# A change to a kernel

A Trainium2 kernel in raw Bass. Each change is traced through the code before it is run; then its result is given, and at the end why.

## The inputs

The reference program's inputs, by name, type and shape:

~~~text
x: float32 [8, 256, 512]
ctx_2048: float32 [8, 256, 512]
g_xattn: float32 [1]
g_ffn: float32 [1]
L0_xattn_time_decay: float32 [512]
L0_xattn_time_first: float32 [512]
L0_ffn_Wg: float32 [512, 4]
L0_ffn_bg: float32 [4]
L0_ffn_W1: float32 [4, 512, 2048]
L0_ffn_W2: float32 [4, 2048, 512]
~~~

## The kernel

This version passes the check below. Parts that the changes do not touch are left out, as marked.

~~~python
from contextlib import ExitStack
import math
import numpy as np
import concourse.bass as bass
from concourse import mybir
P = 128
BATCH, SEQ, D = 8, 256, 512
N = BATCH * SEQ
E, H, TOPK = 4, 2048, 2
CAP = N // E
TT = N // P
CT = D // P
HT = H // P
ST = CAP // P
SPT = SEQ // P
GROUPS = (1, 2, 2, 2, 1)
NG = len(GROUPS)
FIRST = tuple(SPT * sum(GROUPS[:g]) for g in range(NG + 1))
UNITS = NG * CT
UN = 2 * SEQ
RING = 8
SHIFT = 7.5
DIGIT = 3
LANES = 1 << DIGIT
ROUNDS = 10
Q = P // (E * LANES)
HB = 4
WARM = 12
FAR = 10000.0
EPS = 1e-5
START = 4
U_LEAST = -62.0
ALU = mybir.AluOpType
ACT = mybir.ActivationFunctionType
AX = mybir.AxisListType
# ... lines 36 to 40 left out
RMAX = bass.bass_isa.ReduceOp.max
C_ID, C_TRI, C_GRP, C_IOTA, C_TOK, C_TIE, C_RESET, C_ONE, C_LANE = 0, 128, 256, 384, 512, 528, 544, 672, 680
C_ALL = C_LANE + ROUNDS
def shift(r):
    return DIGIT * (ROUNDS - 1 - r)
def tiles_of(g):
    return range(FIRST[g], FIRST[g + 1])
def runs(a, b):
    cuts = [a] + [t for t in range(a + 1, b) if t % RING == 0] + [b]
    return list(zip(cuts[:-1], cuts[1:]))
def group_of(tile):
    return max(g for g in range(NG) if FIRST[g] <= tile)
def stats_in(step):
    if step < 0:
        return [t for g in range(2) for t in tiles_of(g)]
    found = []
    for g in range(2, NG):
        last = CT * (g - 1)
        for k, t in enumerate(tiles_of(g)):
            if last - len(tiles_of(g)) + 1 + k == step:
                found.append(t)
    return found
def moments_in(step):
    return [g for g in range(1, NG) if CT * (g - 1) == step]
def rows_in(step):
    if step < 0:
        return list(tiles_of(0))
    g = step // CT + 1
    if g >= NG:
        return []
    tiles = list(tiles_of(g))
    half = (len(tiles) + 1) // 2
    at = step % CT - (1 if g > 1 else 0)
    return tiles[half * at:half * (at + 1)] if 0 <= at < 2 else []
def rows_out(step):
    g = step // CT - 1
    if g < 0:
        return []
    k = step % CT
    tiles = tiles_of(g)
    return [tiles[k]] if k < len(tiles) else []
def constant_table():
# ... lines 83 to 86 left out
    t[:, C_ONE:C_ONE + LANES] = np.tile(np.eye(LANES), (P // LANES, 1))
# ... lines 88 to 94 left out
def program(nc, x, ctx_in, g_xattn, g_ffn, time_decay, time_first, wg, bg, w1, w2, consts, out):
    xn2_table = nc.dram_tensor("xn2_table", (N, D), F32, kind="Internal").ap()
# ... lines 97 to 104 left out
    with stack:
        def sb(name, shape, dt=F32):
            return stack.enter_context(nc.sbuf_tensor(name, shape, dt))
        def sem(name):
            return stack.enter_context(nc.semaphore(name))
# ... lines 110 to 119 left out
        wg_raw = sb("wg_raw", [P, CT, E])
        wg_mean = sb("wg_mean", [P, E])
        bg_b = sb("bg_b", [P, E])
        gates = sb("gates", [P, 2])
        tgate = sb("tgate", [P, 2])
        td = sb("td", [P, 2, CT])
        chan = sb("chan", [P, 7, CT])
        r2_all = sb("r2_all", [P, TT])
        def part(home, at, dims, dt=F32):
            cols = math.prod(dims)
            words = cols * (2 if dt in (F16, BF16) else 4) // 4
            v = home[:, at[0]:at[0] + words]
            at[0] += words
            v = v if dt == F32 else v.bitcast(dt)
            if len(dims) == 2:
                return v.rearrange("p (a b) -> p a b", a=dims[0])
            if len(dims) == 3:
                return v.rearrange("p (a b c) -> p a b c", a=dims[0], b=dims[1])
            return v
        x_sb = rows[:, :].rearrange("p (t d) -> p t d", t=TT)
        w2_raw = rows[:, :].rearrange("p (t d) -> p t d", t=HT)
        at = [0]
        c_sb = part(early, at, (RING, D))
        ek = part(early, at, (RING, D))
        assert at[0] <= 8 * 1024
        at = [0]
        w1_hi = part(early, at, (CT, H), F16)
        w1_lo = part(early, at, (CT, H), F16)
        assert at[0] <= 8 * 1024
        at = [0]
        mv = part(arena, at, (RING, D))
        decay = part(arena, at, (CT, 2 * UN))
        den = part(arena, at, (2, UN))
        num = part(arena, at, (2, UN))
        rden = part(arena, at, (2, UN))
        y_a = part(arena, at, (2, UN))
        x1t = part(arena, at, (2, CT, UN))
        xn2 = part(arena, at, (RING, D))
        state = part(arena, at, (2, 2 * UN + 8))
        assert at[0] <= 23 * 1024
        at = [0]
        prob_x = part(arena, at, (TT // Q, P))
        scratch = part(arena, at, (TT // Q * P,), BF16)
        beats = part(arena, at, (TT, E * E))
        ties = part(arena, at, (TT, E * E))
        tot = part(arena, at, (2 * E * TT,))
        inc = part(arena, at, (2 * E * TT,))
        pre = part(arena, at, (2 * E * TT,))
        at = [0]
        w2_hi = part(arena, at, (HT, D), F16)
        w2_lo = part(arena, at, (HT, D), F16)
        h_hi = part(arena, at, (HT, CAP), F16)
        h_lo = part(arena, at, (HT, CAP), F16)
        tok = part(arena, at, (ST, D))
        tok_hi = part(arena, at, (CT, CAP), F16)
        tok_lo = part(arena, at, (CT, CAP), F16)
        h_f = part(arena, at, (HB, CAP))
        y_c = part(arena, at, (2, D))
        assert at[0] <= 23 * 1024
        spent = h_f[:, :, :].rearrange("p a c -> p (a c)").bitcast(BF16).rearrange("p (a c) -> p a c", a=2)
        hot = part(arena, at, (TT, P), F16)
        assert at[0] <= 24 * 1024
        bn1 = sb("bn1", [P, TT, 6])
        mv1 = sb("mv1", [P, TT, 2])
        var1 = sb("var1", [P, TT])
        r1 = sb("r1", [P, TT])
        nb1 = sb("nb1", [P, TT])
        sum2 = sb("sum2", [P, TT])
        neg2 = sb("neg2", [P, TT])
        sq2 = sb("sq2", [P, TT])
        var2 = sb("var2", [P, TT])
        square = sb("square", [P, D], BF16)
        bn2 = sb("bn2", [P, SPT * GROUPS[-1], 6])
        mv2 = sb("mv2", [P, SPT * GROUPS[-1], 2])
        mhalf = sb("mhalf", [P, TT])
        lg = sb("lg", [P, TT, E])
        assigned = sb("assigned", [P, TT, E])
        lmax = sb("lmax", [P, TT])
        psum_r = sb("psum_r", [P, TT])
        prob = sb("prob", [P, TT, E])
        pex = sb("pex", [P, TT, E])
        cand = sb("cand", [P, 2], I32)
        base = sb("base", [P, 2], I32)
        nxt = sb("nxt", [P, 2], I32)
        digit = sb("digit", [P, 2], I32)
        cnt = sb("cnt", [P, 2])
        spot = sb("spot", [P, LANES], F16)
        reached = sb("reached", [P, LANES])
        steps_up = sb("steps_up", [P, 2])
        group16 = sb("group16", [P, P], F16)
        kept = sb("kept", [P, 2, ST])
        flags = sb("flags", [P, 2, E, TT], BF16)
        pos = sb("pos", [P, 2, E, TT])
        posi = sb("posi", [P, E, TT], I32)
        slot_a = sb("slot_a", [P, E, TT], I32)
        slot_b = sb("slot_b", [P, E, TT], I32)
        in_a = sb("in_a", [P, E, TT, ST], F16)
        put = sb("put", [P, E, TT, ST * 4], F16)
        vals = sb("vals", [P, E, TT, 4], F16)
        rest = sb("rest", [P, E, TT])
        idx = sb("idx", [P, E, ST], U32)
        plist = sb("plist", [P, E, ST])
        wmax = sb("wmax", [P, 2, 4])
        wtop = sb("wtop", [P, 2])
        wall = sb("wall", [P, 2])
        wpow = sb("wpow", [P, 2])
        down = sb("down", [P, 2])
        up = sb("up", [P, 2])
        yscale = sb("yscale", [P, ST])
        ps = stack.enter_context(nc.psum_tensor("ps", [P, 8, 512], F32))
        PX, PR, PL = 4, [5, 6], 7
        PC, PW, PF, PG, PI = 7, 4, 5, 6, 4
        PH, PY, PT, PT0 = [0, 1, 6, 7], [2, 3], [4, 5], [2, 3, 4, 5]
        s_cst = sem("constants_landed")
        s_td = sem("channel_scalars_landed")
        s_wg = sem("router_landed")
        s_x = [sem(f"x_landed_{k}") for k in range(SPT + NG - 1)]
        s_c = [sem(f"ctx_landed_{k}") for k in range(NG + 1)]
        s_x1st = [sem(f"x1_stored_{g}") for g in range(NG)]
        s_xn2st = [sem(f"xn2_stored_{g}") for g in range(NG)]
        s_w1 = sem("w1_landed")
        s_w2 = sem("w2_landed")
        setup_d = sem("setup_dve")
        setup_a = sem("setup_act")
        setup_p = sem("setup_pe")
        s_decay = sem("decay_ready")
        s_mhalf = sem("mhalf_ready")
        s_bn1 = sem("bn1_done")
        s_mv1 = sem("moments1_ready")
        s_var1 = sem("var1_done")
        s_r1 = sem("r1_ready")
        s_nb = sem("shift1_ready")
        s_ek = sem("ek_rows_ready")
        s_m = sem("m_rows_ready")
        s_kv = sem("m_and_ek_transposed")
        s_xt = sem("x_transposed")
        s_scan = sem("state_scanned")
        s_fix = sem("state_starts_set")
        s_den = sem("den_ready")
        s_num = sem("num_ready")
        s_ln = sem("ln_done")
        s_r = sem("rden_ready")
        s_y = sem("y_ready")
        s_x1t = sem("x1t_ready")
        s_row = sem("x1_rows_in_psum")
        s_lgt = sem("logits_in_psum")
        s_x1 = sem("x1_rows_ready")
        s_neg2 = sem("neg2_done")
        s_sq2 = sem("squares_summed")
        s_bn2 = sem("bn2_done")
        s_mv2 = sem("moments2_ready")
        s_var2 = sem("var2_done")
        s_r2 = sem("r2_ready")
        s_xn2 = sem("xn2_ready")
        b_dve = sem("stage_b_dve")
        b_exp = sem("exp_done")
        b_shift = sem("shifted_ready")
        b_rsum = sem("softmax_sum_ready")
        b_wide = sem("wide_probs_ready")
        b_lanes = sem("lanes_filled")
        b_cand = sem("cand_ready")
        b_cnt = sem("count_ready")
        b_spot = sem("counts_placed")
        b_reached = sem("lanes_reached")
        b_lane_n = sem("lanes_counted")
        b_digit = sem("digit_ready")
        b_base = sem("base_ready")
        b_next = sem("next_base_ready")
        b_thr = sem("threshold_ready")
        b_thrall = sem("threshold_everywhere")
        b_p = sem("list_weights_steps")
        b_flags = sem("flags_ready")
        b_prefix = sem("prefix_ready")
        b_hot = sem("hot_ready")
        b_hotused = sem("hot_used")
        b_taken = sem("list_taken")
        c_tok = [sem(f"tokens_landed_{k}") for k in range(ST)]
        c_tokt = sem("tokens_transposed")
        c_tokhi = sem("token_hi_ready")
        c_toklo = sem("token_lo_ready")
        c_wtop = sem("weight_top_ready")
        c_wmaxed = sem("weight_chunks_reduced")
        c_wall = sem("weight_top_shared")
        c_topt = sem("weight_top_transposed")
        c_w2sum = sem("w2_magnitudes_summed")
        c_wpow = sem("weight_power_ready")
        c_wpow2 = sem("weight_power_bounded")
        c_wpow3 = sem("weight_power_inverted")
        c_down = sem("weight_scale_ready")
        c_w1hi = sem("w1_hi_ready")
        c_w1lo = sem("w1_lo_ready")
        c_w2hi = sem("w2_hi_ready")
        c_w2lo = sem("w2_lo_ready")
        c_h = sem("h_in_psum")
        c_gelu = sem("gelu_ready")
        c_hhi = sem("h_hi_ready")
        c_hlo = sem("h_lo_ready")
        c_y = sem("y_in_psum")
        c_yscs = sem("yscale_steps")
        c_yout = sem("y_rows_ready")
        c_add = [sem("rows_added_0"), sem("rows_added_1")]
        def start(eng, *sems):
            for x in sems:
                eng.sem_inc(x, START)
        passed = {name: sem(f"passed_{name}") for name in ("pe", "act", "pool", "dve")}
        def hold(eng, name):
            eng.sem_inc(passed[name], 1)
        def pair(u, first, last):
            both = ps[:, 2 * (u % 2):2 * (u % 2) + 2, :].rearrange("p b s -> p (b s)")
            return both[:, first:last]
        def length(u):
            return GROUPS[u // CT] * SEQ
        def starts(ap, u):
            return ap.rearrange("p (b s) -> p b s", s=SEQ)[:, :, 0:1]
        block = stack.enter_context(nc.Block())
        @block.sync
        def _(sp):
            def rows_of(v, first, last):
                return v[:, first:last, :]
            for t in range(SPT):
                sp.dma_start(x_sb[:, t:t + 1, :], rows_of(x_v, t, t + 1)).then_inc(s_x[t], 16)
            sp.dma_start(cst[:, :], consts).then_inc(s_cst, 16)
            sp.dma_start(c_sb[:, 0:SPT, :], rows_of(c_v, 0, SPT)).then_inc(s_c[0], 16)
            for g in range(1, NG):
                a, b = FIRST[g], FIRST[g + 1]
                sp.dma_start(x_sb[:, a:b, :], rows_of(x_v, a, b)).then_inc(s_x[SPT + g - 1], 16)
                if g == 1:
                    sp.dma_start(c_sb[:, a:b, :], rows_of(c_v, a, b)).then_inc(s_c[1], 16)
                    sp.dma_start(wg_raw[:, :, :], wg.rearrange("(k p) e -> p k e", p=P)).then_inc(s_wg, 16)
                    sp.dma_start(bg_b[:, :], bg.partition_broadcast(P)).then_inc(s_wg, 16)
                if g == 2:
                    sp.dma_start(c_sb[:, a:RING, :], rows_of(c_v, a, RING)).then_inc(s_c[2], 16)
            start(sp, s_w1, s_w2)
            sp.wait_ge(s_m, FIRST[3] - RING)
            sp.dma_start(c_sb[:, 0:FIRST[3] - RING, :], rows_of(c_v, RING, FIRST[3])).then_inc(s_c[3], 16)
            sp.wait_ge(s_m, FIRST[4] - RING)
            sp.dma_start(c_sb[:, FIRST[3] - RING:FIRST[4] - RING, :], rows_of(c_v, FIRST[3], FIRST[4])).then_inc(s_c[4], 16)
            sp.wait_ge(s_m, FIRST[5] - RING)
            sp.dma_start(c_sb[:, FIRST[4] - RING:FIRST[5] - RING, :], rows_of(c_v, FIRST[4], FIRST[5])).then_inc(s_c[5], 16)
            sp.dma_start(w1_raw[:, :, :], w1_v[:, 0]).then_inc(s_w1, 16)
            for g in range(NG):
                a, b = FIRST[g], FIRST[g + 1]
                sp.wait_ge(s_x1, b)
                sp.dma_start(out_v[:, a:b, :], x_sb[:, a:b, :]).then_inc(s_x1st[g], 16)
                sp.wait_ge(s_xn2, b)
                for i, j in runs(a, b):
                    sp.dma_start(xn2_v[:, i:j, :], xn2[:, i % RING:i % RING + j - i, :]).then_inc(s_xn2st[g], 16)
            for g in range(NG):
                sp.wait_ge(s_x1st[g], 16)
            sp.dma_start(w2_raw[:, :, :], w2_v[:, 0]).then_inc(s_w2, 16)
            with sp.Fori(1, E) as e:
                sp.wait_ge(c_w1hi, START + e * CT)
                sp.wait_ge(c_w1lo, START + e * CT)
                sp.dma_start(w1_raw[:, :, :], w1_v[:, bass.ds(e, 1)].rearrange("p a k h -> p (a k) h")).then_inc(s_w1, 16)
                sp.wait_ge(c_w2hi, START + e * HT)
                sp.wait_ge(c_w2lo, START + e * HT)
                sp.dma_start(w2_raw[:, :, :], w2_v[:, bass.ds(e, 1)].rearrange("p a t d -> p (a t) d")).then_inc(s_w2, 16)
        @block.tensor
        def _(pe):
            start(pe, b_prefix, c_tokt, c_h, c_y)
            def kv(u):
                g, ct = u // CT, u % CT
                if u >= 2:
                    pe.wait_ge(s_den if GROUPS[g] > 1 else s_num, u - 1)
                for i, t in enumerate(tiles_of(g)):
                    if ct == 0:
                        pe.wait_ge(s_ek, t + 1)
                    nc.tensor.transpose(pair(u, length(u) + i * P, length(u) + (i + 1) * P), ek[:, t % RING, ct * P:(ct + 1) * P], ident)
                if u >= 2:
                    pe.wait_ge(s_num, u - 1)
                for i, t in enumerate(tiles_of(g)):
                    if ct == 0:
                        pe.wait_ge(s_m, t + 1)
                    last = nc.tensor.transpose(pair(u, i * P, (i + 1) * P), mv[:, t % RING, ct * P:(ct + 1) * P], ident)
                last.then_inc(s_kv, 1)
            def xt(u):
                g, ct = u // CT, u % CT
                if u >= 1:
                    pe.wait_ge(s_x1t, u)
                for i, t in enumerate(tiles_of(g)):
                    last = nc.tensor.transpose(ps[:, PX, i * P:(i + 1) * P], x_sb[:, t, ct * P:(ct + 1) * P], ident)
                last.then_inc(s_xt, 1)
            def residual_rows(t):
                g = group_of(t)
                part_t = slice((t - FIRST[g]) * P, (t - FIRST[g] + 1) * P)
                pe.wait_ge(s_x1t, CT * (g + 1))
                if t >= 2:
                    pe.wait_ge(s_x1, t - 1)
                for k in range(CT):
                    last = nc.tensor.transpose(ps[:, PR[t % 2], k * P:(k + 1) * P], x1t[:, g % 2, k, part_t], ident)
# ... lines 410 to 433 left out
            def top_everywhere(count, m, bank):
                pe.wait_ge(c_wtop, START + count)
                nc.tensor.transpose(ps[:, bank, 0:P], wtop[:, m:m + 1].to_broadcast([P, P]), ident).then_inc(c_topt, 1)
            top_everywhere(1, 0, PW)
            pe.wait_ge(b_wide, 1)
# ... lines 439 to 455 left out
            def next_list(e):
                for t in range(TT):
                    if t % (TT // 2) == 0:
                        pe.wait_ge(b_hot, e * 2 + t // (TT // 2) + 3)
                    last = nc.tensor.matmul(ps[:, PI, 0:ST * 4], hot[:, t, :],
                                            put[:, bass.ds(e + 1, 1), t, :].rearrange("p a c -> p (a c)"),
                                            start=t == 0, stop=t == TT - 1)
                last.then_inc(b_hotused, 1)
            def tokens(done, blocks):
                for s in range(ST):
                    pe.wait_ge(c_tok[s], (done + 1) * 16)
                pe.wait_ge(b_taken, done * 2 + 2)
                for k in blocks:
                    if k >= 2:
                        pe.wait_ge(c_tokhi, START + done * CT + k - 1)
                        pe.wait_ge(c_toklo, START + done * CT + k - 1)
                    for s in range(ST):
                        last = nc.tensor.transpose(ps[:, PT[k % 2], s * P:(s + 1) * P], tok[:, s, k * P:(k + 1) * P], ident)
                    last.then_inc(c_tokt, 1)
            def keep_warm(count):
                for k in range(count):
                    nc.tensor.matmul(ps[:, PH[0], :], w1_hi[:, 0, 0:P], w1_hi[:, 0, 0:CAP], start=True, stop=True)
            def first_tokens():
                pe.wait_ge(c_w1hi, START + CT)
                keep_warm(WARM)
                pe.wait_ge(b_taken, 2)
                for s in range(ST):
                    if s > 0:
                        keep_warm(3)
                    pe.wait_ge(c_tok[s], 16)
                    for k in range(CT):
                        last = nc.tensor.transpose(ps[:, PT0[k], s * P:(s + 1) * P], tok[:, s, k * P:(k + 1) * P], ident)
                        if s == ST - 1:
                            last.then_inc(c_tokt, 1)
# ... lines 490 to 507 left out
            def down_block(e, s):
                pe.wait_ge(c_yout, START + e * ST + max(s - 1, 0))
                for t in range(HT):
                    if s == 0:
                        pe.wait_ge(c_hhi, START + e * HT + t + 1)
                        pe.wait_ge(c_hlo, START + e * HT + t + 1)
                        pe.wait_ge(c_w2hi, START + e * HT + t + 1)
                        pe.wait_ge(c_w2lo, START + e * HT + t + 1)
                    for n, (h, w) in enumerate(((h_hi, w2_hi), (h_hi, w2_lo), (h_lo, w2_hi))):
                        last = nc.tensor.matmul(ps[:, PY[s % 2], :], h[:, t, s * P:(s + 1) * P], w[:, t, :],
                                                start=t == 0 and n == 0, stop=t == HT - 1 and n == 2)
                last.then_inc(c_y, 1)
# ... lines 520 to 534 left out
        def _(act):
# ... lines 536 to 551 left out
            def set_decay(k):
                v = decay[:, k, :].rearrange("p (b s) -> p b s", s=SEQ)[:, :, 1:SEQ]
                nc.scalar.activation(v, v, ACT.Identity, bias=chan[:, 1, k:k + 1]).then_inc(s_decay, 1)
            def exp_rows(t):
                act.wait_ge(s_nb, 2 * (group_of(t) + 1))
                if t >= RING:
                    act.wait_ge(s_kv, CT * (group_of(t - RING) + 1))
                nc.scalar.activation(ek[:, t % RING, :], x_sb[:, t, :], ACT.Exp,
                                     bias=nb1[:, t:t + 1], scale=r1[:, t:t + 1]).then_inc(s_ek, 1)
            def take_rows(t):
                act.wait_ge(s_row, t + 1)
                nc.scalar.activation(x_sb[:, t, :], ps[:, PR[t % 2], :], ACT.Copy, accum_out=sum2[:, t:t + 1]).then_inc(s_x1, 1)
            def sum_squares(t):
                act.wait_ge(s_x1, t + 1)
                nc.scalar.activation(neg2[:, t:t + 1], sum2[:, t:t + 1], ACT.Copy, scale=-1.0 / D).then_inc(s_neg2, 1)
                act.wait_ge(s_neg2, t + 1)
                nc.scalar.activation(square[:, :], x_sb[:, t, :], ACT.Square, bias=neg2[:, t:t + 1],
                                     accum_out=sq2[:, t:t + 1]).then_inc(s_sq2, 1)
            def one_over_den(u):
                cols = slice(0, length(u))
                act.wait_ge(s_den, u + 1)
                if u >= 2:
                    act.wait_ge(s_y, u - 1)
                nc.scalar.activation(rden[:, u % 2, cols], den[:, u % 2, cols], ACT.Ln,
                                     scale=chan[:, 5, u % CT:u % CT + 1]).then_inc(s_ln, 1)
                act.wait_ge(s_ln, u + 1)
                nc.scalar.activation(rden[:, u % 2, cols], rden[:, u % 2, cols], ACT.Exp, scale=-1.0).then_inc(s_r, 1)
# ... lines 579 to 598 left out
            def w1_high(e):
                act.wait_ge(c_down, START + 2 * e + 1)
                for k in range(CT):
                    nc.scalar.activation(w1_hi[:, k, :], w1_raw[:, k, :], ACT.Copy, scale=down[:, 0:1]).then_inc(c_w1hi, 1)
            def w2_magnitudes(e):
                act.wait_ge(s_w2, START + (e + 1) * 16)
                act.wait_ge(c_hlo, START + e * HT)
                for k in range(CT):
                    some = w2_raw[:, k * HT // CT:(k + 1) * HT // CT, :].rearrange("p a b -> p (a b)")
                    act.wait_ge(c_w2sum, START + e * CT + max(k - 1, 0))
                    nc.scalar.activation(spent[:, k % 2, :], some, ACT.Abs, scale=1.0 / (HT * D // CT),
                                         accum_out=wmax[:, 1, k:k + 1]).then_inc(c_w2sum, 1)
            def token_high(done, blocks, bank=PT * 2):
                for k in blocks:
                    act.wait_ge(c_tokt, START + done * CT + k + 1)
                    nc.scalar.copy(tok_hi[:, k, :], ps[:, bank[k], :]).then_inc(c_tokhi, 1)
# ... lines 615 to 638 left out
                token_high(e + 1, (0, 1))
                w2_magnitudes(e + 1)
                token_high(e + 1, (2, 3))
            gelu_and_w2(E - 1)
        @block.gpsimd
        def _(pool):
            start(pool, c_wall)
            nc.gpsimd.memset(mhalf[:, :], -0.5).then_inc(s_mhalf, 1)
            pool.wait_ge(s_mhalf, 1)
            def scales1(g):
                some = slice(FIRST[g], FIRST[g + 1])
                pool.wait_ge(s_mv1, FIRST[g + 1])
                hold(pool, "pool")
                nc.gpsimd.tensor_scalar(var1[:, some], mv1[:, some, 1], EPS, None, ALU.add).then_inc(s_var1, 1)
                pool.wait_ge(s_var1, g + 1)
                nc.gpsimd.tensor_tensor(r1[:, some], var1[:, some], mhalf[:, some], ALU.pow).then_inc(s_r1, 1)
            def m_rows(t):
                if t < SPT:
                    pool.wait_ge(s_c[0], 16)
                elif t < FIRST[2]:
                    pool.wait_ge(s_c[1], 16)
                elif t < RING:
                    pool.wait_ge(s_c[2], 16)
                else:
                    pool.wait_ge(s_c[group_of(t) + 1 if t >= FIRST[3] else 3], 16)
                pool.wait_ge(s_ek, t + 1)
                hold(pool, "pool")
                nc.gpsimd.tensor_tensor(mv[:, t % RING, :], ek[:, t % RING, :], c_sb[:, t % RING, :], ALU.mult).then_inc(s_m, 1)
            def quotient(u):
                cols = slice(0, length(u))
                pool.wait_ge(s_r, u + 1)
                pool.wait_ge(s_num, u + 1)
                if u >= 2:
                    pool.wait_ge(s_x1t, u - 1)
                nc.gpsimd.tensor_tensor(y_a[:, u % 2, cols], num[:, u % 2, cols], rden[:, u % 2, cols], ALU.mult).then_inc(s_y, 1)
            def scales2(g):
                some = slice(FIRST[g], FIRST[g + 1])
                if g < NG - 1:
                    pool.wait_ge(s_sq2, FIRST[g + 1])
                    hold(pool, "pool")
                    nc.gpsimd.tensor_scalar(var2[:, some], sq2[:, some], 1.0 / D, EPS, ALU.mult, ALU.add).then_inc(s_var2, 1)
                else:
                    pool.wait_ge(s_mv2, FIRST[g + 1] - FIRST[g])
                    hold(pool, "pool")
                    nc.gpsimd.tensor_scalar(neg2[:, some], mv2[:, :, 0], -1.0, None, ALU.mult).then_inc(s_neg2, 1)
                    nc.gpsimd.tensor_scalar(var2[:, some], mv2[:, :, 1], EPS, None, ALU.add).then_inc(s_var2, 1)
                pool.wait_ge(s_var2, g + 1)
                nc.gpsimd.tensor_tensor(r2_all[:, some], var2[:, some], mhalf[:, some], ALU.pow).then_inc(s_r2, 1)
            def norm2(t):
                pool.wait_ge(s_r2, group_of(t) + 1)
                if t >= FIRST[NG - 1]:
                    pool.wait_ge(s_neg2, FIRST[NG - 1] + 1)
                if t >= RING:
                    g = group_of(t - RING)
                    pool.wait_ge(s_xn2st[g], 16 * len(runs(FIRST[g], FIRST[g + 1])))
                hold(pool, "pool")
                nc.gpsimd.tensor_scalar(xn2[:, t % RING, :], x_sb[:, t, :], neg2[:, t:t + 1], r2_all[:, t:t + 1],
                                        ALU.add, ALU.mult).then_inc(s_xn2, 1)
            scales1(0)
            for t in rows_in(-1):
                m_rows(t)
            scales1(1)
            for u in range(UNITS):
                for t in rows_in(u):
                    m_rows(t)
                before = u // CT - 2
                if before >= 0:
                    if u % CT == 0:
                        scales2(before)
                    for t in tiles_of(before)[u % CT:u % CT + 1]:
                        norm2(t)
                for g in moments_in(u):
                    if g > 1:
                        scales1(g)
                quotient(u)
            scales2(NG - 2)
            scales2(NG - 1)
            def share_top(count, m):
                pool.wait_ge(c_wtop, START + count)
                pool.wait_ge(c_wpow, START + count - 1)
                hold(pool, "pool")
                nc.gpsimd.partition_all_reduce(wall[:, m:m + 1], wtop[:, m:m + 1], P, RMAX).then_inc(c_wall, 1)
            def gather(e):
                pool.wait_ge(b_taken, 2 * e + 1)
                hold(pool, "pool")
                for s in range(ST):
                    nc.gpsimd.indirect_dma_start(tok[:, s, :], None, xn2_table,
                                                 bass.IndirectOffsetOnAxis(ap=idx[:, e, s:s + 1], axis=0),
                                                 bounds_check=N - 1, compute_op=ALU.bypass).then_inc(c_tok[s], 16)
            def scatter(e, tiles):
                for s in tiles:
                    pool.wait_ge(c_yout, START + e * ST + s + 1)
                    hold(pool, "pool")
                    nc.gpsimd.indirect_dma_start(out_rows, bass.IndirectOffsetOnAxis(ap=idx[:, e, s:s + 1], axis=0),
                                                 y_c[:, s % 2, :], None,
                                                 bounds_check=N - 1, compute_op=ALU.add).then_inc(c_add[s % 2], 16)
            def added(e):
                for n in range(2):
                    pool.wait_ge(c_add[n], (e + 1) * 16 * ST // 2)
            for t in range(FIRST[NG - 2], TT):
                norm2(t)
            for g in range(NG):
                pool.wait_ge(s_xn2st[g], 16 * len(runs(FIRST[g], FIRST[g + 1])))
                pool.wait_ge(s_x1st[g], 16)
            gather(0)
            for e in range(E - 1):
                pool.wait_ge(c_tokt, START + (e + 1) * CT)
                gather(e + 1)
                share_top(2 * e + 3, 0)
                scatter(e, [0, 1, 2])
                share_top(2 * e + 4, 1)
                scatter(e, [3])
                added(e)
            scatter(E - 1, range(ST))
            added(E - 1)
        @block.vector
        def _(dve):
            start(dve, b_flags, c_toklo, c_wtop, c_wpow, c_wpow2, c_down, c_w1lo, c_w2lo, c_hhi, c_hlo, c_yscs, c_yout)
            nc.vector.memset(ones32[:, :], 1.0 / D).then_inc(setup_d, 1)
            nc.vector.memset(decay[:, :, :].rearrange("p a b -> p (a b)"), 0.0).then_inc(setup_d, 1)
            dve.wait_ge(s_td, 16 * 4)
            nc.vector.tensor_scalar(chan[:, 2, :], td[:, 1, :], U_LEAST, None, ALU.max).then_inc(setup_d, 1)
            dve.wait_ge(setup_d, 3)
            nc.vector.tensor_scalar(chan[:, 4, :], chan[:, 2, :], 0.0, SHIFT, ALU.min, ALU.add).then_inc(setup_d, 1)
            def moments(t):
                dve.wait_ge(s_x[t if t < SPT else SPT + group_of(t) - 1], 16)
                nc.vector.bn_stats(bn1[:, t, :], x_sb[:, t, :]).then_inc(s_bn1, 1)
            def gather_moments(t):
                dve.wait_ge(s_bn1, t + 1)
                nc.vector.bn_aggr(mv1[:, t, :], bn1[:, t, :]).then_inc(s_mv1, 1)
            def shifts1(g):
                some = slice(FIRST[g], FIRST[g + 1])
                dve.wait_ge(s_r1, g + 1)
                nc.vector.tensor_tensor(nb1[:, some], mv1[:, some, 0], r1[:, some], ALU.mult).then_inc(s_nb, 1)
                dve.wait_ge(s_nb, 2 * g + 1)
                nc.vector.tensor_scalar(nb1[:, some], nb1[:, some], -1.0, -SHIFT, ALU.mult, ALU.add).then_inc(s_nb, 1)
            def scan(u):
                size = 2 * length(u)
                dve.wait_ge(s_kv, u + 1)
                if u < CT:
                    dve.wait_ge(s_decay, u + 1)
                if u >= 2:
                    dve.wait_ge(s_num, u - 1)
                nc.vector.tensor_tensor_scan(state[:, u % 2, 1:size + 1], decay[:, u % CT, 0:size], pair(u, 0, size),
                                             0.0, ALU.mult, ALU.add).then_inc(s_scan, 1)
            def set_starts(u):
                size = 2 * length(u)
                dve.wait_ge(s_scan, u + 1)
                nc.vector.tensor_copy(starts(state[:, u % 2, 0:size], u), starts(pair(u, 0, size), u)).then_inc(s_fix, 1)
            def sums(u):
                n, size, c = u % 2, length(u), chan[:, 3, u % CT:u % CT + 1]
                dve.wait_ge(s_fix, u + 1)
                if u >= 2:
                    dve.wait_ge(s_ln, u - 1)
                nc.vector.scalar_tensor_tensor(den[:, n, 0:size], state[:, n, size:2 * size], c, pair(u, size, 2 * size),
                                               ALU.mult, ALU.add).then_inc(s_den, 1)
                if u >= 2:
                    dve.wait_ge(s_y, u - 1)
                nc.vector.scalar_tensor_tensor(num[:, n, 0:size], state[:, n, 0:size], c, pair(u, 0, size),
                                               ALU.mult, ALU.add).then_inc(s_num, 1)
            def residual(u):
                g, ct, size = u // CT, u % CT, length(u)
                dve.wait_ge(s_y, u + 1)
                dve.wait_ge(s_xt, u + 1)
                if g >= 2:
                    dve.wait_ge(s_lgt, FIRST[g - 1])
                nc.vector.scalar_tensor_tensor(x1t[:, g % 2, ct, 0:size], y_a[:, u % 2, 0:size], chan[:, 6, ct:ct + 1],
                                               ps[:, PX, 0:size], ALU.mult, ALU.add).then_inc(s_x1t, 1)
            def top_chunk(k):
                dve.wait_ge(s_w1, START + 16)
                nc.vector.tensor_reduce(wmax[:, 0, k:k + 1], w1_raw[:, k, :], AX.X, ALU.max,
                                        apply_absolute_value=True).then_inc(c_wmaxed, 1)
            for g in range(2):
                for t in tiles_of(g):
                    moments(t)
                for t in tiles_of(g):
                    gather_moments(t)
                if g == 0:
                    shifts1(0)
            dve.wait_ge(setup_a, 5)
            nc.vector.tensor_scalar(chan[:, 6, :], chan[:, 5, :], tgate[:, 0:1], None, ALU.mult).then_inc(setup_d, 1)
            for u in range(UNITS):
                scan(u)
                if u == 0:
                    shifts1(1)
                for t in stats_in(u):
                    moments(t)
                set_starts(u)
                for t in stats_in(u):
                    gather_moments(t)
                if u > 0:
                    residual(u - 1)
                if u == 2:
                    dve.wait_ge(setup_p, 1)
                    nc.vector.tensor_copy(wg_mean[:, :], ps[:, PL, 0:E]).then_inc(setup_p, 1)
                    dve.wait_ge(setup_p, 2)
                    nc.vector.tensor_tensor(wg_c[:, :, :], wg_raw[:, :, :], wg_mean[:, :].unsqueeze(1).to_broadcast([P, CT, E]),
                                            ALU.subtract).then_inc(setup_d, 1)
                sums(u)
                for g in moments_in(u):
                    if g > 1:
                        shifts1(g)
            top_chunk(0)
            residual(UNITS - 1)
            nc.vector.memset(ones16[:, :], 1.0).then_inc(setup_d, 1)
            dve.wait_ge(s_cst, 16)
            nc.vector.tensor_copy(tri16[:, :], cst[:, C_TRI:C_TRI + P]).then_inc(setup_d, 1)
            nc.vector.tensor_copy(group16[:, :], cst[:, C_GRP:C_GRP + P]).then_inc(setup_d, 1)
            top_chunk(1)
            for i, t in enumerate(tiles_of(NG - 1)):
                dve.wait_ge(s_x1, t + 1)
# ... lines 850 to 855 left out
            dve.wait_ge(c_wmaxed, CT)
            nc.vector.tensor_reduce(wtop[:, 0:1], wmax[:, 0, :], AX.X, ALU.max).then_inc(c_wtop, 1)
            steps = [0]
            def step(ins, of=1):
                steps[0] += of
                ins.then_inc(b_dve, 1)
                dve.wait_ge(b_dve, steps[0])
            def over_experts(ap):
                return ap.unsqueeze(2).to_broadcast([P, TT, E])
            dve.wait_ge(s_r2, NG)
            dve.wait_ge(s_lgt, TT)
            step(nc.vector.tensor_tensor(lg[:, :, :], ps[:, PL, 0:TT * E].rearrange("p (t e) -> p t e", e=E),
                                         over_experts(r2_all[:, :]), ALU.mult))
            step(nc.vector.tensor_tensor(lg[:, :, :], lg[:, :, :], bg_b[:, :].unsqueeze(1).to_broadcast([P, TT, E]), ALU.add))
            mine = lg[:, :, :].unsqueeze(3).to_broadcast([P, TT, E, E])
# ... lines 871 to 892 left out
            def widest(count, m, bank):
                dve.wait_ge(c_topt, count)
                nc.vector.tensor_reduce(wall[:, m:m + 1], ps[:, bank, 0:P], AX.X, ALU.max).then_inc(c_wall, 1)
            def power_of(count, m):
                dve.wait_ge(c_wall, START + count)
                nc.vector.tensor_scalar(wpow[:, m:m + 1].bitcast(I32), wall[:, m:m + 1].bitcast(I32), 0x7F800000, None,
                                        ALU.bitwise_and).then_inc(c_wpow, 1)
            def bounded_power(count, m):
                dve.wait_ge(c_wpow, START + count)
                nc.vector.tensor_scalar(wpow[:, m:m + 1], wpow[:, m:m + 1], 2.0 ** -100, 0.125, ALU.max, ALU.mult).then_inc(c_wpow2, 1)
            def scales_of(count, m):
                dve.wait_ge(c_wpow2, START + count)
                nc.vector.tensor_copy(up[:, m:m + 1], wpow[:, m:m + 1]).then_inc(c_wpow3, 1)
                nc.vector.reciprocal(down[:, m:m + 1], wpow[:, m:m + 1]).then_inc(c_down, 1)
            def power_scale(count, m):
                power_of(count, m)
                bounded_power(count, m)
                scales_of(count, m)
                dve.wait_ge(c_down, START + count)
# ... lines 912 to 933 left out
            def lane(r):
                return cst[:, C_LANE + r:C_LANE + r + 1].bitcast(I32)
# ... lines 936 to 954 left out
                dve.wait_ge(b_lane_n, r + 1)
                nc.vector.tensor_scalar(reached[:, :], ps[:, PC, 0:LANES], float(CAP), None, ALU.is_ge, ALU.add,
                                        accum_out=steps_up[:, 0:1]).then_inc(b_reached, 1)
                dve.wait_ge(b_reached, r + 1)
                nc.vector.tensor_scalar(digit[:, 0:1], steps_up[:, 0:1], -1.0, float(1 << shift(r)), ALU.add, ALU.mult).then_inc(b_digit, 1)
                dve.wait_ge(b_digit, r + 1)
                if r == 0:
                    nc.vector.tensor_tensor(cand[:, 0:1], digit[:, 0:1], lane(1), ALU.bitwise_or).then_inc(b_cand, 1)
                elif r < ROUNDS - 1:
                    dve.wait_ge(b_next, r)
                    nc.vector.tensor_tensor(cand[:, 0:1], digit[:, 0:1], nxt[:, 0:1], ALU.bitwise_or).then_inc(b_cand, 1)
            dve.wait_ge(b_base, ROUNDS - 1)
            nc.vector.tensor_tensor(base[:, 0:1], base[:, 0:1], digit[:, 0:1], ALU.bitwise_or).then_inc(b_thr, 1)
            step(nc.vector.tensor_scalar(vals[:, :, :, 3], rest[:, :, :], 2048.0, None, ALU.mult))
            dve.wait_ge(b_thrall, 1)
            thr_b = ps[:, PW, 0:E * LANES].rearrange("p (e l) -> p e l", e=E)[:, :, 0:1].to_broadcast([P, E, TT])
            nc.vector.tensor_tensor(flags[:, 0], prob_e, thr_b, ALU.is_gt).then_inc(b_flags, 1)
            nc.vector.tensor_tensor(flags[:, 1], prob_e, thr_b, ALU.is_equal).then_inc(b_flags, 1)
            dve.wait_ge(b_prefix, START + 2)
            step(nc.vector.tensor_copy(tot[:, :], ps[:, PG, 0:2 * E * TT]))
            step(nc.vector.tensor_tensor_scan(inc[:, :], cst[:, C_RESET:C_RESET + 2 * E * TT], tot[:, :], 0.0, ALU.mult, ALU.add))
            step(nc.vector.tensor_tensor(pre[:, :], inc[:, :], tot[:, :], ALU.subtract))
            step(nc.vector.tensor_tensor(pre[:, :], pre[:, :], ps[:, PF, 0:2 * E * TT], ALU.add))
            pre4 = pre[:, :].rearrange("p (a e t) -> p a e t", a=2, e=E)
            above = inc[:, :].rearrange("p (a e t) -> p a e t", a=2, e=E)[:, 0, :, TT - 1:TT].to_broadcast([P, E, TT])
            step(nc.vector.tensor_tensor(pre4[:, 1], pre4[:, 1], above, ALU.add))
            step(nc.vector.scalar_tensor_tensor(pos[:, :, :, :].rearrange("p a e t -> p (a e t)"), pre[:, :], -FAR,
                                                flags[:, :, :, :].rearrange("p a e t -> p (a e t)"), ALU.add, ALU.mult))
            step(nc.vector.scalar_tensor_tensor(posi[:, :, :], pos[:, 0], FAR, pos[:, 1], ALU.add, ALU.add))
            nc.vector.tensor_scalar(slot_b[:, :, :], posi[:, :, :], P - 1, None, ALU.bitwise_and).then_inc(b_dve, 1)
            step(nc.vector.tensor_scalar(slot_a[:, :, :], posi[:, :, :], 7, None, ALU.logical_shift_right), 2)
            step(nc.vector.tensor_tensor(in_a[:, :, :, :], slot_a[:, :, :].unsqueeze(3).to_broadcast([P, E, TT, ST]),
                                         cst[:, C_IOTA:C_IOTA + ST].unsqueeze(1).unsqueeze(1).to_broadcast([P, E, TT, ST]),
                                         ALU.is_equal))
            def slots(e):
                nc.vector.tensor_tensor(put[:, e, :, :].rearrange("p t (a c) -> p t a c", a=ST),
                                        in_a[:, e].unsqueeze(3).to_broadcast([P, TT, ST, 4]),
                                        vals[:, e].unsqueeze(2).to_broadcast([P, TT, ST, 4]), ALU.mult)
                if e >= 1:
                    dve.wait_ge(b_hotused, e)
                for n in range(2):
                    half = slice(n * TT // 2, (n + 1) * TT // 2)
                    nc.vector.tensor_tensor(hot[:, half, :],
                                            cst[:, C_IOTA:C_IOTA + P].unsqueeze(1).to_broadcast([P, TT // 2, P]),
                                            slot_b[:, e, half].unsqueeze(2).to_broadcast([P, TT // 2, P]),
                                            ALU.is_equal).then_inc(b_hot, 1)
            def take_list(e):
                dve.wait_ge(b_hotused, e + 1)
                lists = ps[:, PI, 0:ST * 4].rearrange("p (a c) -> p a c", a=ST)
                nc.vector.tensor_copy(idx[:, e, :], lists[:, :, 0]).then_inc(b_taken, 1)
                nc.vector.tensor_copy(kept[:, 0, :], lists[:, :, 3]).then_inc(b_p, 1)
                dve.wait_ge(b_p, e * 2 + 1)
                nc.vector.scalar_tensor_tensor(kept[:, 1, :], kept[:, 0, :], 1.0 / 2048, lists[:, :, 2], ALU.mult, ALU.add).then_inc(b_p, 1)
                dve.wait_ge(b_p, e * 2 + 2)
                nc.vector.scalar_tensor_tensor(plist[:, e, :], kept[:, 1, :], 1.0 / 2048, lists[:, :, 1], ALU.mult, ALU.add).then_inc(b_taken, 1)
            def weight_scale(count, m, raw):
                flat = raw.rearrange("p a b -> p (a b)")
                nc.vector.tensor_reduce(wtop[:, m:m + 1], flat, AX.X, ALU.max, apply_absolute_value=True).then_inc(c_wtop, 1)
                power_scale(count, m)
            def w2_top(e):
                dve.wait_ge(c_w2sum, START + (e + 1) * CT)
                nc.vector.tensor_reduce(wtop[:, 1:2], wmax[:, 1, :], AX.X, ALU.max).then_inc(c_wtop, 1)
            def w1_low(e, parts):
                dve.wait_ge(c_w1hi, START + (e + 1) * CT)
                for q in parts:
                    some = slice(q * CAP, (q + 1) * CAP)
                    nc.vector.scalar_tensor_tensor(w1_lo[:, :, some], w1_raw[:, :, some], down[:, 0:1], w1_hi[:, :, some],
                                                   ALU.mult, ALU.subtract).then_inc(c_w1lo, 1)
            def token_low(done, blocks, bank=PT * 2):
                for k in blocks:
                    dve.wait_ge(c_tokhi, START + done * CT + k + 1)
                    nc.vector.tensor_tensor(tok_lo[:, k, :], ps[:, bank[k], :], tok_hi[:, k, :], ALU.subtract).then_inc(c_toklo, 1)
            def halves_of_h_and_w2(e, first, last):
                hold(dve, "dve")
                with dve.Fori(first, last) as g:
                    for q in range(HB):
                        at = g * HB + q
                        one = bass.ds(at, 1)
                        def row(ap):
                            return ap[:, one, :].rearrange("p a d -> p (a d)")
                        dve.wait_ge(c_w2hi, START + e * HT + at + 1)
                        nc.vector.scalar_tensor_tensor(row(w2_lo), row(w2_raw), down[:, 1:2], row(w2_hi),
                                                       ALU.mult, ALU.subtract).then_inc(c_w2lo, 1)
                        dve.wait_ge(c_gelu, START + e * HT + at + 1)
                        nc.vector.tensor_scalar(row(h_hi), h_f[:, q, :], down[:, 0:1], None, ALU.mult).then_inc(c_hhi, 1)
                        dve.wait_ge(c_hhi, START + e * HT + at + 1)
                        nc.vector.scalar_tensor_tensor(row(h_lo), h_f[:, q, :], down[:, 0:1], row(h_hi),
                                                       ALU.mult, ALU.subtract).then_inc(c_hlo, 1)
            def row_scale(e):
                nc.vector.tensor_scalar(yscale[:, :], plist[:, e, :], tgate[:, 1:2], up[:, 0:1],
                                        ALU.mult, ALU.mult).then_inc(c_yscs, 1)
                dve.wait_ge(c_yscs, START + 2 * e + 1)
                nc.vector.tensor_scalar(yscale[:, :], yscale[:, :], up[:, 1:2], None, ALU.mult).then_inc(c_yscs, 1)
                dve.wait_ge(c_yscs, START + 2 * e + 2)
            def take_y(e, s):
                dve.wait_ge(c_y, START + e * ST + s + 1)
                if e > 0 or s >= 2:
                    dve.wait_ge(c_add[s % 2], 16 * (e * (ST // 2) + s // 2))
                nc.vector.tensor_scalar(y_c[:, s % 2, :], ps[:, PY[s % 2], :], yscale[:, s:s + 1], None, ALU.mult).then_inc(c_yout, 1)
            slots(0)
            take_list(0)
            w2_top(0)
            widest(2, 1, PC)
            power_scale(2, 1)
            dve.wait_ge(c_tok[1], 16)
            w1_low(0, (0, 1))
            token_low(0, range(CT), PT0)
            w1_low(0, (2, 3))
            for e in range(E - 1):
                dve.wait_ge(c_y, START + e * ST)
                halves_of_h_and_w2(e, 0, 2)
                slots(e + 1)
                halves_of_h_and_w2(e, 2, HT // HB)
                take_list(e + 1)
                row_scale(e)
                dve.wait_ge(s_w1, START + (e + 2) * 16)
                weight_scale(e * 2 + 3, 0, w1_raw)
                take_y(e, 0)
                w1_low(e + 1, range(CT))
                take_y(e, 1)
                token_low(e + 1, (0, 1))
                take_y(e, 2)
                token_low(e + 1, (2, 3))
                w2_top(e + 1)
                power_scale(e * 2 + 4, 1)
                take_y(e, 3)
            dve.wait_ge(c_y, START + (E - 1) * ST)
            halves_of_h_and_w2(E - 1, 0, HT // HB)
            row_scale(E - 1)
            for s in range(ST):
                take_y(E - 1, s)
_INS = ["x", "ctx_2048", "g_xattn", "g_ffn", "L0_xattn_time_decay", "L0_xattn_time_first",
        "L0_ffn_Wg", "L0_ffn_bg", "L0_ffn_W1", "L0_ffn_W2"]
def kernel(**inputs):
    import concourse.bacc as bacc
    from concourse.bass_utils import run_bass_kernel_spmd
    nc = bacc.Bacc("TRN2", target_bir_lowering=False, num_devices=1)
    arrays, args = {}, []
    for name in _INS:
        a = np.ascontiguousarray(inputs[name])
        arrays[f"in_{name}"] = a
        args.append(nc.dram_tensor(f"in_{name}", a.shape, mybir.dt.from_np(a.dtype), kind="ExternalInput").ap())
    arrays["in_constants"] = constant_table()
    args.append(nc.dram_tensor("in_constants", (P, C_ALL), F32, kind="ExternalInput").ap())
    args.append(nc.dram_tensor("result", (BATCH, SEQ, D), F32, kind="ExternalOutput").ap())
    program(nc, *args)
    r = run_bass_kernel_spmd(nc, [arrays], core_ids=[0])
    return r.results[0]["result"]
~~~

## The check

Each version is built for the chip and then run in the instruction-level simulator with its race detector on. The run must end, and the outputs must be finite and agree with the reference within bounds. A version can fail by a data race, a semaphore race, a deadlock, NaN or inf, wrong values, a read of memory that it has not written, or a refusal by the build. The simulator fills memory that was never written with NaN and refuses most reads of bytes that still belong to an earlier tile. The race detector takes semaphore waits and drains, with what follows from them, as order. Queue order serves between TensorE's matmuls and transposes, except in the row-tile case below; on another engine it does not order a compute instruction's write after an earlier compute instruction's read, whatever the distance. It also counts as data races, when nothing orders them, two engines on one PSUM bank and 32-partition quadrant, reads included; two matmuls from different row tiles of one tiling mode into one bank and quadrant; and two Pool instructions in which different Q7 cores both read or both write the same 16 partitions, the cores being counted from each operand's start partition. A wait on an engine's compute instruction covers its earlier compute instructions. Most reads of SBUF or PSUM bytes last written under another tensor's name are refused, padding included.

## Change 1, to the kernel above

~~~diff
--- before.py
+++ after.py
@@ -222,6 +222,7 @@
         wmax = sb("wmax", [P, 2, 4])
         wtop = sb("wtop", [P, 2])
         wall = sb("wall", [P, 2])
+        wfirst = sb("wfirst", [P, 2])
         wpow = sb("wpow", [P, 2])
         down = sb("down", [P, 2])
         up = sb("up", [P, 2])
@@ -301,6 +302,7 @@
         c_wmaxed = sem("weight_chunks_reduced")
         c_wall = sem("weight_top_shared")
         c_topt = sem("weight_top_transposed")
+        c_first = sem("all_reduce_loaded")
         c_w2sum = sem("w2_magnitudes_summed")
         c_wpow = sem("weight_power_ready")
         c_wpow2 = sem("weight_power_bounded")
@@ -741,6 +743,8 @@
                 pool.wait_ge(s_xn2st[g], 16 * len(runs(FIRST[g], FIRST[g + 1])))
                 pool.wait_ge(s_x1st[g], 16)
             gather(0)
+            nc.gpsimd.partition_all_reduce(wfirst[:, :], r2_all[:, 0:2], P, RMAX).then_inc(c_first, 1)
+            pool.wait_ge(c_first, 1)
             for e in range(E - 1):
                 pool.wait_ge(c_tokt, START + (e + 1) * CT)
                 gather(e + 1)
@@ -1057,9 +1061,9 @@
             widest(2, 1, PC)
             power_scale(2, 1)
             dve.wait_ge(c_tok[1], 16)
-            w1_low(0, (0, 1))
+            w1_low(0, (0,))
             token_low(0, range(CT), PT0)
-            w1_low(0, (2, 3))
+            w1_low(0, (1, 2, 3))
             for e in range(E - 1):
                 dve.wait_ge(c_y, START + e * ST)
                 halves_of_h_and_w2(e, 0, 2)
@@ -1070,9 +1074,10 @@
                 dve.wait_ge(s_w1, START + (e + 2) * 16)
                 weight_scale(e * 2 + 3, 0, w1_raw)
                 take_y(e, 0)
-                w1_low(e + 1, range(CT))
+                w1_low(e + 1, (0, 1))
                 take_y(e, 1)
                 token_low(e + 1, (0, 1))
+                w1_low(e + 1, (2, 3))
                 take_y(e, 2)
                 token_low(e + 1, (2, 3))
                 w2_top(e + 1)
~~~

### Trace

1. Hunks in order.
 - Allocation: new SBUF tensor `wfirst` [P, 2] F32.
 - Semaphores: new `c_first`.
 - Pool: after `gather(0)`, `partition_all_reduce(wfirst[:, :], r2_all[:, 0:2], P, RMAX)` increments `c_first`, then a wait for 1.
 - Vector, expert 0: `w1_low` parts regrouped from (0,1)/(2,3) to (0)/(1,2,3) around `token_low(0, ...)`.
 - Vector loop: `w1_low(e + 1, range(CT))` split; parts 2 and 3 move behind `take_y(e, 1)` and `token_low(e + 1, (0, 1))`.

2. Space and semaphores. `wfirst` takes 8 bytes of payload per partition. Growth is small, and the total cannot be formed because some allocations are left out. The printed semaphores come to well under 150 after the addition, against the 256 on the core, of which some are reserved.

3. Does the new reduction read written bytes? `r2_all[:, 0:2]` is columns 0 and 1. FIRST is 0, 2, 6, 10, 14, 16, so `scales2(0)` writes exactly these columns with `.then_inc(s_r2, 1)`, under the name `r2_all`. Before `gather(0)`, Pool ran `norm2(15)`, whose `pool.wait_ge(s_r2, group_of(t) + 1)` waits for 5. That covers the first write on all Q7 cores. Both operands are F32 in SBUF, start at partition 0 and have two columns; no PSUM is touched. The form is that of `share_top`, with one column more.

4. Can the reduction conflict with other Pool reads of `r2_all`? The Trainium skill says consecutive Pool instructions are not a barrier between Q7 cores. `norm2` reads `r2_all` too. Its completion raises `s_xn2`; SP stores only after `sp.wait_ge(s_xn2, b)`; Pool then waits `s_xn2st[g]` for every group before `gather(0)`. All `norm2` instructions are therefore finished. The next all-reduce, `share_top(3, 0)`, uses `wtop` and `wall` and comes after `pool.wait_ge(c_first, 1)`. The gather DMAs in flight write `tok` and read `idx`, which are disjoint from `wfirst`.

5. `hold` is absent before the new instruction. Elsewhere on Pool it stands after waits; here the last instructions are DMA issues, with no new wait to pass. `c_first` has one increment and one wait for 1, so no other increment can meet it. The wait needs nothing from another engine, so it cannot form a cycle.

6. Expert 0 on Vector. `c_w1lo` goes START+1 after part 0, then START+2..START+4 after `token_low`. Can `token_low` wait on something that needs part 1? It waits `c_tokhi`; ACT's `token_high` waits `c_tokt`; PE's `first_tokens` waits `c_w1hi`, `b_taken` and `c_tok`, with no `c_w1lo`. No cycle shows. Part order is still 0, 1, 2, 3, so each count still names the same columns of `w1_lo`.

7. Loop, e = 0. Parts 0 and 1 bring `c_w1lo` to START+6. `take_y(0, 1)` waits `c_y` START+2; `down_block(0, 1)` waits `c_yout` START+0 and the h and w2 halves, all finished. `token_low(1, (0, 1))` waits `c_tokhi`, fed by `tokens`, whose waits are `c_tok` and `b_taken`. Parts 2 and 3 then bring START+8. At e = 1 the counts end at START+12, and at e = 2 at START+16. For e > 0, `take_y(e, 1)` also waits `c_add[1]` from `scatter(e - 1, [3])`, which precedes this iteration's gather work on Pool.

8. Does the later write of parts 2 and 3 hit a reader or a rewritten source? PE's old reads of `w1_lo` precede `down_block(e, 0)`, and `take_y(e, 0)` already waited for its `c_y`. `w1_raw` is reloaded only after SP's `c_w1lo` wait for all four parts and the `c_w1hi` wait. `down[:, 0:1]` is rewritten in the next iteration; `power_scale(e * 2 + 4, 1)` writes column 1 only.

9. Could a consumer have used `c_yout` to imply all of `w1_lo`? `up_product` is left out, so its waits cannot be read. The printed SP wait names `c_w1lo` itself, and Pool and `down_block` do not read `w1_lo`.

10. PSUM. `w1_low` touches none. Each `token_low` still waits `c_tokhi` for its block, and `tokens` waits `c_toklo` before blocks 2 and 3 reuse bank 4 or 5; that order is unchanged.

11. Weighing. The riskiest new access is the Pool read of `r2_all[:, 0:2]`, closed by `pool.wait_ge(s_r2, group_of(t) + 1)` and by the `s_xn2st` waits. The reordering keeps counts, columns and arithmetic. The forecast is a pass, with the hidden `up_product` as the remaining doubt.

Verdict before the run: it passes the check (chance of passing: 90 in 100).

### Result

The version passed the check. It also gave the right result on a Trainium2 chip.

## Why change 1 passed

A near version failed with a data race:

~~~text
RaceCondition: Single-core race (core 0)
WRITE(wtop) without proper synchronization with prior op READ(wtop) which is Pool instruction #85, but this WRITE is only synchronized with Pool instructions through #79.
Prior Instruction I-2803 :  PL PartitionAllReduce wait:S[weight_top_ready]>=6 out=[dt.float32@wfirst_set:[[2, 128], [1, 2]]] in=[dt.float32@wtop_set:[[2, 128], [1, 2]]] isa_opcode=240 verify=True op_name=PartitionAllReduce _channels=128 _reduce_op=ReduceOp.max  update:S[all_reduce_loaded]++1
[cut]
~~~

From that version to this one:

~~~diff
--- before.py
+++ after.py
@@ -744,6 +744,5 @@
                 pool.wait_ge(s_x1st[g], 16)
             gather(0)
-            pool.wait_ge(c_wtop, START + 2)
-            nc.gpsimd.partition_all_reduce(wfirst[:, :], wtop[:, :], P, RMAX).then_inc(c_first, 1)
+            nc.gpsimd.partition_all_reduce(wfirst[:, :], r2_all[:, 0:2], P, RMAX).then_inc(c_first, 1)
             pool.wait_ge(c_first, 1)
             for e in range(E - 1):
~~~

The place most easily broken is the source operand of the new Pool instruction: a read that no other engine waits for. `c_first` is waited on only by `pool.wait_ge(c_first, 1)`, so Vector learns nothing from it directly.

With `r2_all[:, 0:2]` as source no such wait is needed. In the printed code the only writer is `scales2`. Its group 0 instruction fills these two columns, and `norm2(15)` has already waited for `s_r2` to reach 5. No printed line writes them again. `wfirst` has no other user.

The near version read `wtop[:, :]` instead, after `c_wtop` reached 6 (START+2). Vector writes `wtop` again; the next write is likely the `tensor_reduce` of `weight_scale(e * 2 + 3, 0, w1_raw)` at e = 0. The message says that write was synchronized only through Pool #79, while the read is #85. The rule, from the check and the message, is that a write after another engine's read needs a wait covering that read.

In `share_top` the reads of `wtop` are protected: each increments `c_wall`, and `power_of` waits on `c_wall` before Vector rewrites that column.

The trace in hindsight. The forecast was right. Step 3 decided the side of the earlier write: the first write of `r2_all` is waited for; step 4's finding, that Pool's other readers are finished, was not needed. One statement is false: step 7 says that `down_block(0, 1)` waits for the h and w2 halves, but those waits stand under `if s == 0:`, so only `down_block(0, 0)` makes them and `down_block(0, 1)` waits on `c_yout` alone. The forecast does not depend on it. What is missing is the side on which the near version failed: step 4 asks about other Pool reads of `r2_all`, yet no step says that nothing rewrites those columns afterwards, or that Vector never waits on `c_first`.

Step 8's "PE's old reads of `w1_lo` precede `down_block(e, 0)`" rests on left-out PE lines. Step 9 names `up_product` as unseen; the pass settles both doubts for the check, and the chip run gave the right result.

To carry over. When an extra instruction on one engine reads an existing buffer and only that engine waits for it, look for later writers of the buffer on other engines, as well as the write before the read. A source in SBUF that is never written again needs no further wait on the other engines.
